# A change to a kernel

A Trainium2 kernel in raw Bass. Each change is traced through the code before it is run; then its result is given, and at the end why.

## The inputs

From the reference program:

~~~python
kernel_name = 'mk_flamingo_gated_d2_seqx_r8_10b4d6'
~~~

The reference program's inputs, by name, type and shape:

~~~text
x: float32 [4, 256, 256]
ctx_1024: float32 [4, 1601, 128]
mask_BxS2_bf1: bool [4, 1601]
g_xattn: float32 [2]
g_ffn: float32 [2]
L0_xattn_Wq: float32 [256, 256]
L0_xattn_bq: float32 [256]
L0_xattn_Wk: float32 [128, 256]
L0_xattn_bk: float32 [256]
L0_xattn_Wv: float32 [128, 256]
L0_xattn_bv: float32 [256]
L0_xattn_Wkv_dca: float32 [128, 512]
L0_xattn_bkv_dca: float32 [512]
L0_xattn_qn_w: float32 [16]
L0_xattn_qn_b: float32 [16]
L0_xattn_kn_w: float32 [16]
L0_xattn_kn_b: float32 [16]
L0_xattn_kn_dca_w: float32 [16]
L0_xattn_kn_dca_b: float32 [16]
L0_xattn_Wo: float32 [256, 256]
L0_xattn_bo: float32 [256]
L0_ffn_sw1: float32 [128, 256]
L0_ffn_swg: float32 [128, 256]
L0_ffn_sw2: float32 [256, 128]
L0_ffn_rw1: float32 [16, 128, 64]
L0_ffn_rwg: float32 [16, 128, 64]
L0_ffn_rw2: float32 [16, 64, 128]
L0_ffn_Wg: float32 [16, 256]
L0_ffn_Wdown: float32 [64, 256]
L0_ffn_Wup: float32 [256, 64]
L0_ffn_biases: float32 [16]
L1_xattn_Wq: float32 [256, 2048]
L1_xattn_Wk: float32 [128, 1024]
L1_xattn_Wv: float32 [128, 1024]
L1_xattn_Wo: float32 [2048, 256]
L1_ffn_W_up: float32 [1024, 256]
L1_ffn_W_gate: float32 [1024, 256]
L1_ffn_W_down: float32 [256, 1024]
~~~

## The kernel

This version passes the check below. Parts that the changes do not touch are left out, as marked.

~~~python
from contextlib import ExitStack
import concourse.bass as bass
from concourse import mybir
F32 = mybir.dt.float32
BF16 = mybir.dt.bfloat16
U8 = mybir.dt.uint8
ALU = mybir.AluOpType
# ... lines 8 to 13 stand in the diff
TAIL = S2 - 12 * 128
TMAIN = NMAIN - 12 * 128
H = 16
NT = B * S // 128
E = 16
SCALE1 = 1.0 / float(128.0 ** 0.5)
NEG = 1e30
INS = ["x", "ctxT", "ctxk", "mrow", "mcol", "mtail", "gates", "wk0", "wv0", "wo0", "bo0", "prm",
       "sw1T", "swgT", "sw2T", "rw1T", "rwgT", "rw2T", "WgT", "WdT", "WuT", "bias_e",
       "wqT1", "wkT1", "wvT1", "wo1", "wup", "wgate", "wdown", "ident", "seld", "rsel"]
class Lane:
    def __init__(self, eng, sem):
        self.eng, self.sem, self.n, self.seen = eng, sem, 0, {}
    def wait(self, *after):
        for t in after:
            if t is None:
                continue
            if isinstance(t, list):
                self.wait(*t)
                continue
            sem, v = t
            if self.seen.get(id(sem), 0) < v:
                self.seen[id(sem)] = v
                self.eng.wait_ge(sem, v)
    def do(self, f, *after, sig=True):
        self.wait(*after)
        ins = f()
        if not sig:
            return None
        self.n += 1
        ins.then_inc(self.sem, 1)
        return (self.sem, self.n)
    def last(self):
        return (self.sem, self.n) if self.n else None
def program(nc, a, out):
    root = ExitStack()
    with root:
        def sem(name):
            return root.enter_context(nc.semaphore(name))
        engines = (("pe", nc.tensor), ("dve", nc.vector), ("act", nc.scalar), ("pool", nc.gpsimd), ("sp", nc.sync))
        pe, dve, act, pool, sp = (Lane(e, sem("s_" + n)) for n, e in engines)
        V, T, A, G = nc.vector, nc.tensor, nc.scalar, nc.gpsimd
        nd = [0]
        def sb(name, shape, dt=F32, stack=root):
            return stack.enter_context(nc.sbuf_tensor(name, shape, dt))
        def load(dst, src, *after, lane=None):
            nd[0] += 1
            s = sem(f"d{nd[0]}")
            lane = lane or sp
            lane.wait(*after)
            eng = nc.sync if lane is sp else nc.gpsimd
            eng.dma_start(dst, src).then_inc(s, 16)
            return (s, 16)
        class Counted:
            def __init__(self, name):
                self.s, self.n = sem(name), 0
            def start(self, dst, src, *after):
                sp.wait(*after)
                self.n += 16
                nc.sync.dma_start(dst, src).then_inc(self.s, 16)
                return (self.s, self.n)
        def mm(out_, lhsT, rhs, *after, start=True, stop=True, sig=True):
            return pe.do(lambda: T.matmul(out_, lhsT, rhs, start=start, stop=stop, skip_group_check=True),
                         *after, sig=sig)
        def tp(out_, in_, idn, *after, sig=True):
            return pe.do(lambda: T.transpose(out_, in_, idn), *after, sig=sig)
        def barrier():
# ... lines 81 to 93 stand in the diff
        gat = sb("gat", [128, 4])
        tg = sb("tg", [128, 4])
        cst = sb("cst", [128, 4])
        bns = sb("bns", [128, NT, 6])
        mv = sb("mv", [128, NT, 2])
        rst = sb("rst", [128, NT])
        rsq = sb("rsq", [128, NT])
        xn = sb("xn", [128, 2, D])
        t_x = load(x_sb[:, :, :], a["x"].rearrange("(t p) d -> p t d", p=128))
        t_id = load(idn[:, :], a["ident"])
        t_g = load(gat[:, :], a["gates"].partition_broadcast(128))
        t_c0 = pool.do(lambda: G.memset(cst[:, 0:1], 1e-5))
        t_c1 = pool.do(lambda: G.memset(cst[:, 1:2], 1e-6))
        t_tg = act.do(lambda: A.activation(tg[:, :], gat[:, :], ACT.Tanh), t_g)
        x_tok = [t_x] * NT
        def layernorm_T():
            t = None
            for i in range(NT):
                t1 = dve.do(lambda i=i: V.bn_stats(bns[:, i, :], x_sb[:, i, :]), x_tok[i])
                t = dve.do(lambda i=i: V.bn_aggr(mv[:, i, :], bns[:, i, :]), t1)
            t = act.do(lambda: A.activation(rsq[:, :], mv[:, :, 1], ACT.Sqrt, bias=cst[:, 0:1]), t, t_c0)
            tr = dve.do(lambda: V.reciprocal(rst[:, :], rsq[:, :]), t)
            done, xf = [], [None, None]
            for i in range(NT):
                k = i % 2
                t = dve.do(lambda i=i, k=k: V.tensor_scalar(xn[:, k, :], x_sb[:, i, :], mv[:, i, 0:1], rst[:, i:i + 1],
                                                       ALU.subtract, ALU.mult), tr, xf[k])
                tp(MB[k][:, 0:128], xn[:, k, 0:128], idn[:, :], t, t_id, MBf[k], sig=False)
                xf[k] = tp(MB[k][:, 128:256], xn[:, k, 128:256], idn[:, :])
                MBf[k] = act.do(lambda i=i, k=k: A.copy(xnT[:, :, i * 128:(i + 1) * 128],
                                                   MB[k][:, 0:256].rearrange("p (c n) -> p c n", c=2)), xf[k])
# ... lines 125 to 154 stand in the diff
        oT = sb("oT", [128, 512], F32, L0)
        rec = sb("rec", [128, 16], F32, L0)
        on = sb("on", [128, 16, 16], F32, L0)
        oc = sb("oc", [128, 2, D], F32, L0)
# ... lines 159 to 336 stand in the diff
                mi[0] += 1
# ... lines 338 to 411 stand in the diff
            yield
            if qd < 3:
# ... lines 414 to 465 stand in the diff
        F0 = ExitStack()
        w1 = sb("w1", [128, 2, 2, 128], F32, F0)
        w2 = sb("w2", [128, D], F32, F0)
        wg_ = sb("wg_", [128, 2, E], F32, F0)
        wd_ = sb("wd_", [128, 2, 128], F32, F0)
        wu_ = sb("wu_", [128, D], F32, F0)
        be = sb("be", [128, E], F32, F0)
        rwf = sb("rwf", [128, 2, E * 128], F32, F0)
# ... lines 474 to 485 left out
        wT = sb("wT", [128, B * S], BF16, F0)
# ... lines 487 to 505 left out
        xnt = layernorm_T()
        bf = [None] * 8
        bf[4], bf[5] = MBf
# ... lines 509 to 515 left out
        lg = BANKS[6][:, 0:NT * E].rearrange("p (t e) -> p t e", e=E)
        tpr = act.do(lambda: A.activation(pr[:, :, :], lg, ACT.Sigmoid), t)
        bf[6] = tpr
        t = dve.do(lambda: V.tensor_tensor(pb[:, :, :], pr[:, :, :], be[:, :].unsqueeze(1).to_broadcast([128, NT, E]),
                                           ALU.add), tpr, l_be)
        for i in range(NT):
            t1 = dve.do(lambda i=i: V.max(m8[:, i, :], pb[:, i, :]), t)
            t2 = dve.do(lambda i=i: V.match_replace(pw[:, i, :], m8[:, i, :], pb[:, i, :], -3e38), t1)
        t = dve.do(lambda: V.tensor_tensor(pb[:, :, :], pb[:, :, :], pw[:, :, :], ALU.not_equal), t2)
        t = dve.do(lambda: V.tensor_tensor(pr[:, :, :], pb[:, :, :], pr[:, :, :], ALU.mult), t)
        t = dve.do(lambda: V.tensor_reduce(sm[:, :], pr[:, :, :], AX.X, ALU.add), t)
        t = dve.do(lambda: V.reciprocal(smr[:, :], sm[:, :]), t)
        t = dve.do(lambda: V.scalar_tensor_tensor(out=pw[:, :, :], in0=pr[:, :, :], scalar=2.5,
                                                  in1=smr[:, :].unsqueeze(2).to_broadcast([128, NT, E]),
                                                  op0=ALU.mult, op1=ALU.mult), t)
        t0 = dve.do(lambda: V.memset(pw3[:, :, 3, :], 0.0))
        hb = sb("hb", [128, 2, NT, E], BF16, F0)
        t1 = dve.do(lambda: V.tensor_copy(hb[:, 0, :, :], pw[:, :, :]), t)
        t = dve.do(lambda: V.tensor_copy(pw3[:, :, 0, :], hb[:, 0, :, :]), t1)
        t = dve.do(lambda: V.tensor_tensor(pw[:, :, :], pw[:, :, :], pw3[:, :, 0, :], ALU.subtract), t)
        t = dve.do(lambda: V.tensor_copy(hb[:, 1, :, :], pw[:, :, :]), t)
        t = dve.do(lambda: V.tensor_copy(pw3[:, :, 1, :], hb[:, 1, :, :]), t)
        t = dve.do(lambda: V.tensor_tensor(pw3[:, :, 2, :], pw[:, :, :], pw3[:, :, 1, :], ALU.subtract), t)
        t_wz = pool.do(lambda: G.memset(wT[:, :], 0.0))
        for half in range(2):
# ... lines 541 to 547 stand in the diff
        hsf = [None]
        acf = [None]
        for ch in range(2):
            tok = slice(512 * ch, 512 * ch + 512)
            for m in range(2):
                for c in range(2):
                    t = mm(BANKS[m], w1[:, c, m, :], xnT[:, c, tok], *l_w1, bf[m], start=(c == 0), stop=(c == 1),
                           sig=(c == 1))
            tr = act.do(lambda: A.activation(rr[:, 0, :], BANKS[1], ACT.Relu), t, HX["rr"][0])
            bf[1] = tr
            bf[0] = t1 = dve.do(lambda: V.tensor_tensor(tt_[:, 0, :], BANKS[0], rr[:, 0, :], ALU.mult), tr)
            t_hs = dve.do(lambda: V.tensor_tensor(hsh[:, :], tt_[:, 0, :], rr[:, 0, :], ALU.mult), t1, hsf[0])
            HX["rr"][0] = t_hs
            for c in range(2):
                t = mm(BANKS[2], wd_[:, c, :], xnT[:, c, tok], l_wd, bf[2], start=(c == 0), stop=(c == 1), sig=(c == 1))
            bf[2] = t = act.do(lambda: A.copy(xlX[:, :], BANKS[2]), t, t_sel, xlf[0])
            t = dve.do(lambda: V.tensor_copy(xlH[:, :], xlX[:, :]), t)
            t_xl = xlf[0] = dve.do(lambda ch=ch: V.scalar_tensor_tensor(
                out=xl[:, ch, :], in0=xlH[:, :], scalar=amk[:, 9:10], in1=xlX[:, :], op0=ALU.mult, op1=ALU.add), t, l_am)
            down = []
            for e in range(E + 1):
                if e < E:
                    k = e % 2
                    g1, g2, g3 = 3 * k, 3 * k + 1, 3 * k + 2
                    for m, gb in ((1, g2), (0, g1)):
                        mm(BANKS[gb], rwh[:, m, 128 * e:128 * e + 128], xl[:, ch, :], t_xl, t_rh, bf[gb], start=True,
# ... lines 574 to 580 left out
                    t2 = act.do(lambda k=k: A.activation(r2[:, k, :], rr[:, k, :], ACT.Square), t1)
# ... lines 582 to 593 left out
            for i in range(4):
                tk = 4 * ch + i
# ... lines 596 to 602 left out
        MBf[0], MBf[1] = bf[4], bf[5]
# ... lines 604 to 634 left out
        xnt = layernorm_T()
        bf = [None] * 8
        bf[4], bf[5] = MBf
        t_ct = []
        for b in range(B):
# ... lines 640 to 642 left out
            th = act.do(lambda b=b, k=k: A.copy(cth[:, b, :], ctf[:, k, :]), l_cf[b])
# ... lines 644 to 648 left out
            tk = []
            for m, kk in ((128, slice(0, 12)), (TAIL, slice(12, 13))):
                th = act.do(lambda: A.copy(ckh[0:m, b, kk, :], ckf[0:m, k, kk, :]), lk)
# ... lines 652 to 690 left out
        MBf = [None, None]
        mask_tok = {}
        l_m8 = [None]
        NG = B * 8
# ... lines 695 to 699 left out
        rowtok = {}
# ... lines 701 to 704 left out
        def qproj(g):
# ... lines 706 to 712 left out
            t1 = act.do(lambda: A.copy(qh[:, r, :], PJ), t, qf[r])
# ... lines 714 to 718 left out
        def max1(g):
            b, r, par = g // 8, g % 3, g % 2
            if g % 8 == 0:
                mask_load(b)
            last = None
            for u in range(4):
                lhs = qh[:, r, 128 * u:128 * u + 128]
                for c in range(3):
# ... lines 727 to 729 left out
                    last = MBf[i] = dve.do(lambda u=u, c=c, i=i: V.tensor_tensor_reduce(
# ... lines 731 to 762 left out
        def scores1(g, kt):
            b, r, par = g // 8, g % 3, g % 2
# ... lines 765 to 779 left out
            th = act.do(lambda: A.copy(Ph[k][0:n, :], P1[k][0:n, :]), te, phf[k])
            if kt == 1:
                k0, te0 = hist[-1][0], hist[-1][3]
# ... lines 783 to 788 left out
        def rest1(s_):
            k, n, th, te, tad = hist[s_]
# ... lines 791 to 806 left out
        hist, accd, pvt = [], {}, {}
# ... lines 808 to 846 left out
        for _ in max1(0):
            pass
        NS = NG * NKT
        mg = og = iter(())
        for s_ in range(NS + LAG + 1):
# ... lines 852 to 870 left out
        for _ in og:
            pass
        for _ in out1(NG - 1):
# ... lines 874 to 905 left out
        for i in range(3):
            t1 = dve.do(lambda i=i: V.tensor_scalar(qa[:, :], wr[i][:, :], hs_[:, i:i + 1], None, ALU.is_gt), t_hp, t_qb)
            t2 = dve.do(lambda i=i: V.tensor_scalar(qb_[:, :], wr[i][:, :], sc2[:, i:i + 1], None, ALU.is_lt), t_hn, t_qb)
            t_qb = pool.do(lambda i=i: G.tensor_tensor(tw[i][:, :], qa[:, :], qb_[:, :], ALU.subtract), t1, t2)
            t_tw.append(t_qb)
        xnt = layernorm_T()
        bf = [None] * 8
        bf[4], bf[5] = MBf
# ... lines 914 to 959 left out
        sp.wait(stores)
# ... lines 961 to 965 left out
    def kt(w, c=2):
# ... lines 967 to 982 left out
    rsel = z((128, 4, 4, 128), np.float32)
# ... lines 984 to 991 left out
    prm = np.stack([col(f(g + "kn_w")), col(f(g + "kn_b")), col(f(g + "kn_dca_w")), col(f(g + "kn_dca_b")),
                    col(f(g + "qn_w")), col(f(g + "qn_b")), fz, fz, ind, ahl, om, od], 1)
# ... lines 994 to 997 left out
    ctx = f("ctx_1024")
# ... lines 999 to 1037 left out
~~~

## The check

Each version is built for the chip and then run in the instruction-level simulator with its race detector on. The run must end, and the outputs must be finite and agree with the reference within bounds. A version can fail by a data race, a semaphore race, a deadlock, NaN or inf, wrong values, a read of memory that it has not written, or a refusal by the build. The simulator fills memory that was never written with NaN and refuses most reads of bytes that still belong to an earlier tile.

## Change 1, to the kernel above

~~~diff
--- before.py
+++ after.py
@@ -8,6 +8,7 @@
 ACT = mybir.ActivationFunctionType
 AX = mybir.AxisListType
 B, S, D, KD = 4, 256, 256, 128
+PR0 = [1, 1, 1, 2]
 S2, NDCA = 1601, 16
 NMAIN = S2 - NDCA
 NKT = 13
@@ -81,13 +82,11 @@
             ts = [l.last() for l in (pe, dve, act, pool)]
             for l in (pe, dve, act, pool, sp):
                 l.wait(ts)
-        ST = [root.enter_context(nc.psum_tensor(f"ST{i}", [128, 1024], F32)) for i in range(2)]
-        MB = [root.enter_context(nc.psum_tensor(f"MB{i}", [128, 512], F32)) for i in range(2)]
-        PV = root.enter_context(nc.psum_tensor("PV", [128, 512], F32))
-        MI = root.enter_context(nc.psum_tensor("MI", [128, 512], F32))
-        HB = [ST[0][:, 0:512], ST[0][:, 512:1024], ST[1][:, 0:512], ST[1][:, 512:1024]]
-        BANKS = HB + [MB[0][:, :], MB[1][:, :], PV[:, :], MI[:, :]]
-        HBf, MBf, PVf, MIf = [None] * 4, [None] * 2, [None], [None]
+        BK = [root.enter_context(nc.psum_tensor(f"BK{i}", [128, 512], F32)) for i in range(8)]
+        BANKS = [b_[:, :] for b_ in BK]
+        MB = [BK[4], BK[5]]
+        MI = BK[7]
+        MBf = [None, None]
         x_sb = sb("x_sb", [128, NT, D])
         idn = sb("idn", [128, 128])
         xnT = sb("xnT", [128, 2, B * S])
@@ -125,30 +124,27 @@
                 done.append(MBf[k])
             return done
         L0 = ExitStack()
-        ctxT = sb("ctxT", [128, B, S2], F32, L0)
-        kst = sb("kst", [128, 8, S2], BF16, L0)
-        va = sb("va", [128, NKT, H, 32], F32, L0)
-        vd = sb("vd", [128, H, 32], F32, L0)
-        kc = sb("kc", [128, NKT + 1, D], F32, L0)
+        ctxT = sb("ctxT", [128, 2, S2], F32, L0)
+        kst = sb("kst", [128, 2, 8, S2], BF16, L0)
+        va = sb("va", [128, 2, NKT, H, 17], F32, L0)
+        vd = sb("vd", [128, 2, H, 17], F32, L0)
+        kc = sb("kc", [128, NKT + 3, D], F32, L0)
         wk = sb("wk", [128, 7, D], F32, L0)
-        wkc = sb("wkc", [128, 7, D], F32, L0)
         wv = sb("wv", [128, 4, D], F32, L0)
         wo = sb("wo", [128, 2, D], F32, L0)
         bo = sb("bo", [128, D], F32, L0)
         prm = sb("prm", [128, 12], F32, L0)
-        Q = sb("Q", [128, 8, 512], BF16, L0)
-        sq = sb("sq", [128, 6, D], F32, L0)
-        ss = sb("ss", [128, NKT + 1, H], F32, L0)
-        sr = sb("sr", [128, NKT + 1, H], F32, L0)
-        sd = sb("sd", [128, NKT + 1, H], F32, L0)
+        Q = sb("Q", [128, 2, 8, 512], BF16, L0)
+        sq = sb("sq", [128, 8, D], F32, L0)
+        ss = sb("ss", [128, NKT + 3, H], F32, L0)
         Xt = sb("Xt", [128, 2, 512], F32, L0)
-        kth = sb("kth", [128, 2, S2], BF16, L0)
-        ktl = sb("ktl", [128, 2, S2], BF16, L0)
+        kth = sb("kth", [128, S2], BF16, L0)
+        ktl = sb("ktl", [128, S2], BF16, L0)
         qth = sb("qth", [128, 512], BF16, L0)
         qtl = sb("qtl", [128, 512], BF16, L0)
-        rsf = sb("rsf", [128, 16, 128], F32, L0)
         rsb = sb("rsb", [128, 4, 4, 128], BF16, L0)
-        P0 = [sb(f"P0_{i}", [128, 1024], F32, L0) for i in range(3)]
+        NP = 6
+        P0 = [sb(f"P0_{i}", [128, 512], F32, L0) for i in range(NP)]
         mxp = sb("mxp", [128, 2, 8, 4], F32, L0)
         mmx = sb("mmx", [128, 2, 16], F32, L0)
         mneg = sb("mneg", [16, 2, 128], BF16, L0)
@@ -159,178 +155,201 @@
         ocT = sb("ocT", [128, 2, S], F32, L0)
         yo = sb("yo", [128, D], F32, L0)
         wsum = sb("wsum", [128, 112], F32, L0)
+        rsf = sq[:, :, :].rearrange("p a (b n) -> p (a b) n", n=128)
         t_wk = load(wk[:, :, :], a["wk0"])
+        t_ctx = {0: load(ctxT[:, 0, :], a["ctxT"][0])}
         t_wv = load(wv[:, :, :], a["wv0"])
-        t_rs = load(rsf[:, :, :], a["rsel"])
-        t_rsb = pool.do(lambda: G.tensor_copy(rsb[:, :, :, :].rearrange("p a b n -> p (a b) n"), rsf[:, :, :]), t_rs)
         t_prm = load(prm[:, :], a["prm"])
-        t_ctx = [load(ctxT[:, b, :], a["ctxT"][b]) for b in range(B)]
+        t_rs = load(rsf, a["rsel"])
+        t_ctx[1] = load(ctxT[:, 1, :], a["ctxT"][1])
         t_wo = load(wo[:, :, :], a["wo0"])
         t_bo = load(bo[:, :], a["bo0"].partition_broadcast(128))
-        t_q0 = pool.do(lambda: G.memset(Q[:, :, :], 0.0))
-        t_va = pool.do(lambda: G.memset(va[:, :, :, :], 0.0))
-        t_vd = pool.do(lambda: G.memset(vd[:, :, :], 0.0))
-        t_va1 = pool.do(lambda: G.memset(va[:, 0:12, :, 16:17], 1.0), t_va)
-        t_va2 = pool.do(lambda: G.memset(va[0:TMAIN, 12, :, 16:17], 1.0), t_va)
-        t_vone = dve.do(lambda: V.tensor_scalar(vd[0:TAIL, :, 16:17], va[0:TAIL, 0, :, 16:17], prm[0:TAIL, 8:9], None,
-                                                ALU.mult), t_va1, t_vd, t_prm)
-        t = dve.do(lambda: V.tensor_reduce(wsum[:, :], wk[:, :, :].rearrange("p a (h d) -> p (a h) d", d=16),
-                                           AX.X, ALU.add), t_wk)
+        wk3 = wk[:, :, :].rearrange("p a (h d) -> p (a h) d", d=16)
+        t = dve.do(lambda: V.tensor_reduce(wsum[:, :], wk3, AX.X, ALU.add), t_wk)
         t_wkc = dve.do(lambda: V.scalar_tensor_tensor(
-            out=wkc[:, :, :].rearrange("p a (h d) -> p (a h) d", d=16),
-            in0=wsum[:, :].unsqueeze(2).to_broadcast([128, 112, 16]), scalar=-1.0 / 16,
-            in1=wk[:, :, :].rearrange("p a (h d) -> p (a h) d", d=16), op0=ALU.mult, op1=ALU.add), t)
+            out=wk3, in0=wsum[:, :].unsqueeze(2).to_broadcast([128, 112, 16]), scalar=-1.0 / 16, in1=wk3,
+            op0=ALU.mult, op1=ALU.add), t)
+        t_rsb = act.do(lambda: A.copy(rsb[:, :, :, :].rearrange("p a b n -> p (a b) n"), rsf), t_rs)
+        t_va = []
+        for i in range(2):
+            t_va.append(pool.do(lambda: G.memset(va[:, i, 0:12, :, 16:17], 1.0)))
+            t = pool.do(lambda: G.memset(va[:, i, 12, :, :], 0.0))
+            t_va.append(pool.do(lambda: G.memset(va[0:TMAIN, i, 12, :, 16:17], 1.0), t))
+        t_q0 = pool.do(lambda: G.memset(Q[:, :, :, :], 0.0))
+        t_ss = pool.do(lambda: G.memset(ss[:, :, :], 16.0))
+        t_pv0 = dve.do(lambda: V.memset(BK[6][:, :], 0.0))
+        t_vone = []
+        for i in range(2):
+            t_vone.append(dve.do(lambda: V.tensor_scalar(vd[0:TAIL, i, :, 16:17], va[0:TAIL, i, 0, :, 16:17],
+                                                         prm[0:TAIL, 8:9], None, ALU.mult), t_va, t_prm))
         xnt = layernorm_T()
         def grp(ap):
             return ap.rearrange("p (h d) -> p h d", d=16)
-        state = {"kt": None, "qt": None, "kst": [None], "Q": [None], "va": None, "X": [None, None], "Hh": [None, None], "xi": 0, "bi": 0}
-        def nb():
-            state["bi"] += 1
-            return (state["bi"] - 1) % 4
-        def rstd_heads(lo, hi, n, after, sqfree):
-            t = after
-            for c in range(lo, hi, 6):
-                e = min(hi, c + 6)
-                t1 = act.do(lambda c=c, e=e: A.activation(sq[0:n, 0:e - c, :], kc[0:n, c:e, :], ACT.Square), t, sqfree)
-                sqfree = dve.do(lambda c=c, e=e: V.tensor_reduce(
-                    ss[0:n, c:e, :], sq[0:n, 0:e - c, :].rearrange("p k (h d) -> p k h d", d=16),
-                    AX.X, ALU.add), t1)
-            t1 = act.do(lambda: A.activation(sr[0:n, lo:hi, :], ss[0:n, lo:hi, :], ACT.Sqrt, scale=1.0 / 16,
-                                             bias=cst[0:n, 1:2]), sqfree, t_c1)
-            t1 = dve.do(lambda: V.reciprocal(sd[0:n, lo:hi, :], sr[0:n, lo:hi, :]), t1)
-            v = kc[0:n, lo:hi, :].rearrange("p k (h d) -> p (k h) d", d=16)
-            return dve.do(lambda: V.tensor_tensor(v, v, sd[0:n, lo:hi, :].rearrange("p k h -> p (k h)").unsqueeze(2)
-                                                  .to_broadcast([n, (hi - lo) * 16, 16]), ALU.mult), t1), sqfree
-        def split(bank, fill, n, wcol, hi, lo, after):
-            i = state["xi"] % 2
-            state["xi"] += 1
-            tx = act.do(lambda: A.activation(Xt[:, i, 0:n], bank, ACT.Identity, scale=prm[:, wcol:wcol + 1],
-                                             bias=prm[:, wcol + 1:wcol + 2]), fill, t_prm, state["X"][i])
-            th = dve.do(lambda: V.tensor_copy(hi, Xt[:, i, 0:n]), tx, after)
-            state["X"][i] = tl = dve.do(lambda: V.tensor_tensor(lo, Xt[:, i, 0:n], hi, ALU.subtract), th)
-            return tx, tl
-        def prep(b):
-            free_kst, free_va, free_Q = state["kst"], state["va"], state["Q"]
-            kct = []
+        fr = {"bank": {}, "X": [None, None], "xi": 0, "bi": 0, "sq": [t_rsb, t_rsb], "si": 0, "kt": None, "qt": None,
+              "kc": None, "kcq": None, "ss": t_ss, "kst": [None, None], "va": [None, None], "Q": [None, None],
+              "ctx": [None, None], "PV": t_pv0}
+        ktok, qtok, vtok, rowtok0 = {}, {}, {}, {}
+        def prep(b, banks):
+            par = b % 2
+            if b >= 2:
+                t_ctx[b] = load(ctxT[:, par, :], a["ctxT"][b], fr["ctx"][par])
+            def bank():
+                i = banks[fr["bi"] % len(banks)]
+                fr["bi"] += 1
+                return i, BK[i], fr["bank"].get(i)
+            def stats(lo, hi, n, t):
+                k = fr["si"] % 2
+                fr["si"] += 1
+                s4 = sq[0:n, 4 * k:4 * k + hi - lo, :]
+                t1 = act.do(lambda: A.activation(s4, kc[0:n, lo:hi, :], ACT.Square), t, fr["sq"][k])
+                yield
+                fr["sq"][k] = dve.do(lambda: V.tensor_reduce(
+                    ss[0:n, lo:hi, :], s4.rearrange("p k (h d) -> p k h d", d=16), AX.X, ALU.add), t1, fr["ss"])
+                return fr["sq"][k]
+            st = []
             for kt in range(NKT + 1):
                 n = 128 if kt < 12 else TAIL
                 k0 = min(kt, 12) * 128
                 w = 1 if kt == NKT else 0
-                i = nb()
-                mm(HB[i][0:n, 0:256], ctxT[:, b, k0:k0 + n], wkc[:, w, :], t_ctx[b], t_wkc, HBf[i], sig=False)
-                t = mm(HB[i][0:n, 256:512], ctxT[:, b, k0:k0 + n], wv[:, w, :], t_wv)
-                kct.append(dve.do(lambda n=n, kt=kt, i=i, w=w: V.tensor_tensor(
-                    kc[0:n, kt, :], HB[i][0:n, 0:256], wkc[0:n, 4 + w, :], ALU.add), t, free_kst))
+                i, bk, bf_ = bank()
+                mm(bk[0:n, 0:256], ctxT[:, par, k0:k0 + n], wk[:, w, :], t_ctx[b], t_wkc, bf_, sig=False)
+                t = fr["ctx"][par] = mm(bk[0:n, 256:512], ctxT[:, par, k0:k0 + n], wv[:, w, :], t_wv)
+                tk = dve.do(lambda: V.tensor_tensor(kc[0:n, kt, :], bk[0:n, 0:256], wk[0:n, 4 + w, :], ALU.add), t,
+                            fr["kc"])
                 if kt < NKT:
-                    m = min(n, 128 if kt < 12 else TMAIN)
-                    HBf[i] = dve.do(lambda m=m, kt=kt, i=i: V.tensor_tensor(
-                        va[0:m, kt, :, 0:16], grp(HB[i][0:m, 256:512]), grp(wv[0:m, 2, :]), ALU.add),
-                        t_va1, t_va2, free_va)
+                    m = 128 if kt < 12 else TMAIN
+                    tv = dve.do(lambda: V.tensor_tensor(va[0:m, par, kt, :, 0:16], grp(bk[0:m, 256:512]),
+                                                        grp(wv[0:m, 2, :]), ALU.add), t_va, fr["va"][par])
+                    fr["bank"][i] = tv
                 else:
-                    tv = dve.do(lambda n=n, i=i: V.tensor_tensor(vd[0:n, :, 0:16], grp(HB[i][0:n, 256:512]),
-                                                            grp(wv[0:n, 3, :]), ALU.add), t_vone, free_va)
-                    HBf[i] = dve.do(lambda n=n: V.tensor_scalar(vd[0:n, :, 0:16], vd[0:n, :, 0:16], prm[0:n, 8:9], None,
-                                                           ALU.mult), tv)
-            vtok = HBf[i]
-            t_k12, sf = rstd_heads(0, 12, 128, kct[11], state.get("sq"))
-            t_k14, sf = rstd_heads(12, 14, TAIL, kct[13], sf)
-            free_kt = state["kt"]
-            halves = []
+                    tv = dve.do(lambda: V.tensor_tensor(vd[0:n, par, :, 0:16], grp(bk[0:n, 256:512]),
+                                                        grp(wv[0:n, 3, :]), ALU.add), t_vone, fr["va"][par])
+                    fr["bank"][i] = tv
+                    tv = dve.do(lambda: V.tensor_scalar(vd[0:n, par, :, 0:16], vd[0:n, par, :, 0:16], prm[0:n, 8:9],
+                                                        None, ALU.mult), tv)
+                if kt in (3, 7, 11):
+                    st.append((yield from stats(kt - 3, kt + 1, 128, tk)))
+                elif kt == NKT:
+                    st.append((yield from stats(12, 14, TAIL, tk)))
+                yield
+            vtok[b] = tv
+            for t2 in range(2):
+                i, bk, bf_ = bank()
+                tok = b * S + t2 * 128
+                mm(bk[:, 0:256], xnT[:, 0, tok:tok + 128], wk[:, 2, :], bf_, xnt, start=True, stop=False, sig=False)
+                t = mm(bk[:, 0:256], xnT[:, 1, tok:tok + 128], wk[:, 3, :], start=False, stop=True)
+                fr["bank"][i] = t = dve.do(lambda: V.tensor_tensor(kc[:, 14 + t2, :], bk[:, 0:256], wk[:, 6, :],
+                                                                   ALU.add), t, fr["kcq"])
+                yield
+            st.append((yield from stats(14, 16, 128, t)))
+            yield
+            t = act.do(lambda: A.activation(ss[:, :, :], ss[:, :, :], ACT.Sqrt, scale=1.0 / 16, bias=cst[:, 1:2]), st,
+                       t_c1)
+            t_r = dve.do(lambda: V.reciprocal(ss[:, :, :], ss[:, :, :]), t)
+            yield
+            def scaled(lo, hi, n):
+                v = kc[0:n, lo:hi, :].rearrange("p k (h d) -> p (k h) d", d=16)
+                return pool.do(lambda: G.tensor_tensor(
+                    v, v, ss[0:n, lo:hi, :].rearrange("p k h -> p (k h)").unsqueeze(2)
+                    .to_broadcast([n, (hi - lo) * 16, 16]), ALU.mult), t_r)
+            tq = scaled(14, 16, 128)
+            tks = [scaled(0, 4, 128), scaled(4, 8, 128), scaled(8, 12, 128)]
+            tke = fr["ss"] = scaled(12, 14, TAIL)
+            yield
+            def split(bk, i, fill, n, wcol, hi, lo, after):
+                k = fr["xi"] % 2
+                fr["xi"] += 1
+                fr["bank"][i] = tx = act.do(lambda: A.activation(
+                    Xt[:, k, 0:n], bk, ACT.Identity, scale=prm[:, wcol:wcol + 1], bias=prm[:, wcol + 1:wcol + 2]), fill,
+                    t_prm, fr["X"][k])
+                yield
+                th = dve.do(lambda: V.tensor_copy(hi, Xt[:, k, 0:n]), tx, after)
+                eng, ob = (pool, G) if n > 100 else (dve, V)
+                fr["X"][k] = eng.do(lambda: ob.tensor_tensor(lo, Xt[:, k, 0:n], hi, ALU.subtract), th)
+                return fr["X"][k]
+            i, bk, bf_ = bank()
+            for j in range(4):
+                fill = tp(bk[:, 128 * j:128 * j + 128], kc[:, 14 + j % 2, 128 * (j // 2):128 * (j // 2) + 128], idn[:, :],
+                          tq, t_id, bf_, sig=(j == 3))
+            fr["kcq"] = fill
+            tqs = yield from split(bk[:, :], i, fill, 512, 4, qth[:, :], qtl[:, :], fr["qt"])
+            yield
             for hf_ in range(2):
                 cs = slice(128 * hf_, 128 * hf_ + 128)
+                ht = []
                 for c in range(3):
-                    i = nb()
+                    i, bk, bf_ = bank()
                     for j in range(4):
-                        fill = tp(HB[i][:, 128 * j:128 * j + 128], kc[:, 4 * c + j, cs], idn[:, :], t_k12, t_id, HBf[i],
+                        fill = tp(bk[:, 128 * j:128 * j + 128], kc[:, 4 * c + j, cs], idn[:, :], tks[c], t_id, bf_,
                                   sig=(j == 3))
                     w_ = slice(512 * c, 512 * c + 512)
-                    HBf[i], t = split(HB[i], fill, 512, 0, kth[:, hf_, w_], ktl[:, hf_, w_], free_kt)
-                i = nb()
-                fill = tp(HB[i][:, 0:TAIL], kc[0:TAIL, 12, cs], idn[0:TAIL, 0:TAIL], t_k14, HBf[i])
+                    ht.append((yield from split(bk[:, :], i, fill, 512, 0, kth[:, w_], ktl[:, w_], fr["kt"])))
+                i, bk, bf_ = bank()
+                tp(bk[:, 0:TAIL], kc[0:TAIL, 12, cs], idn[0:TAIL, 0:TAIL], tke, bf_)
+                fill = fr["kc"] = tp(bk[:, 128:128 + TAIL], kc[0:TAIL, 13, cs], idn[0:TAIL, 0:TAIL])
                 w_ = slice(1536, NMAIN)
-                HBf[i], t = split(HB[i][:, 0:TMAIN], fill, TMAIN, 0, kth[:, hf_, w_], ktl[:, hf_, w_], free_kt)
-                i = nb()
-                fill = tp(HB[i][:, 0:TAIL], kc[0:TAIL, 13, cs], idn[0:TAIL, 0:TAIL], HBf[i])
+                ht.append((yield from split(bk[:, 0:TMAIN], i, fill, TMAIN, 0, kth[:, w_], ktl[:, w_], fr["kt"])))
                 w_ = slice(NMAIN, S2)
-                HBf[i], t = split(HB[i][:, TMAIN:TAIL], fill, NDCA, 2, kth[:, hf_, w_], ktl[:, hf_, w_], free_kt)
-                halves.append(t)
-            ktok = []
-            for p in range(8):
-                for c in range(4):
-                    i = nb()
-                    w_ = slice(512 * c, min(512 * c + 512, S2))
-                    n = w_.stop - w_.start
-                    mm(HB[i][:, 0:n], rsb[:, p % 4, 0, :], kth[:, p // 4, w_], halves[p // 4], t_rsb, HBf[i], start=True,
-                       stop=False, sig=False)
-                    t = mm(HB[i][:, 0:n], rsb[:, p % 4, 1, :], ktl[:, p // 4, w_], start=False, stop=True)
-                    parts = [(0, 512, 10)] if c < 3 else [(0, TMAIN, 10), (TMAIN, TAIL, 11)]
-                    for lo, hi, oc_ in parts:
-                        o = kst[:, p, 512 * c + lo:512 * c + hi]
-                        if c % 2:
-                            t1 = dve.do(lambda o=o, i=i, lo=lo, hi=hi, oc_=oc_: V.tensor_scalar(
-                                o, HB[i][:, lo:hi], prm[:, oc_:oc_ + 1], None, ALU.add), t, free_kst)
-                        else:
-                            t1 = act.do(lambda o=o, i=i, lo=lo, hi=hi, oc_=oc_: A.activation(
-                                o, HB[i][:, lo:hi], ACT.Identity, bias=prm[:, oc_:oc_ + 1]), t, free_kst)
-                    HBf[i] = t1
-                    if c == 2:
-                        ta = t1
-                ktok.append([ta, t1])
-            state["kt"] = t
-            t_kc_free = fill
-            qt_ = []
-            for t2 in range(2):
-                i = nb()
-                tok = b * S + t2 * 128
-                mm(HB[i][:, 0:256], xnT[:, 0, tok:tok + 128], wkc[:, 2, :], HBf[i], xnt, start=True, stop=False,
-                   sig=False)
-                t = mm(HB[i][:, 0:256], xnT[:, 1, tok:tok + 128], wkc[:, 3, :], start=False, stop=True)
-                HBf[i] = dve.do(lambda i=i, t2=t2: V.tensor_tensor(kc[:, t2, :], HB[i][:, 0:256], wkc[:, 6, :], ALU.add),
-                                t, t_kc_free)
-                qt_.append(HBf[i])
-            t_q, sf = rstd_heads(0, 2, 128, qt_[1], sf)
-            state["sq"] = sf
-            i = nb()
-            for j in range(4):
-                fill = tp(HB[i][:, 128 * j:128 * j + 128], kc[:, j % 2, 128 * (j // 2):128 * (j // 2) + 128], idn[:, :],
-                          t_q, HBf[i], sig=(j == 3))
-            HBf[i], tq_ = split(HB[i], fill, 512, 4, qth[:, :], qtl[:, :], state["qt"])
-            qtok = []
-            for pp in range(4):
-                i = nb()
-                for j in range(2):
-                    p = 2 * pp + j
-                    w_ = slice(256 * (p // 4), 256 * (p // 4) + 256)
-                    o = HB[i][:, 256 * j:256 * j + 256]
-                    mm(o, rsb[:, p % 4, 2, :], qth[:, w_], tq_, HBf[i], start=True, stop=False, sig=False)
-                    t = mm(o, rsb[:, p % 4, 3, :], qtl[:, w_], start=False, stop=True)
-                act.do(lambda i=i, pp=pp: A.copy(Q[0:64, 2 * pp:2 * pp + 2, 0:256],
-                                                 HB[i][0:64, :].rearrange("p (a n) -> p a n", a=2)),
-                       t, free_Q, t_q0, sig=False)
-                HBf[i] = t1 = act.do(lambda i=i, pp=pp: A.copy(Q[64:128, 2 * pp:2 * pp + 2, 256:512],
-                                                          HB[i][64:128, :].rearrange("p (a n) -> p a n", a=2)))
-                qtok.append(t1)
-            state["qt"] = t
-            state["kst"] = [fill]
-            return ktok, vtok, qtok
+                ht.append((yield from split(bk[:, 128 + TMAIN:128 + TAIL], i, fill, NDCA, 2, kth[:, w_], ktl[:, w_],
+                                            fr["kt"])))
+                yield
+                for p in range(4 * hf_, 4 * hf_ + 4):
+                    if p % 2 == 0:
+                        i, bk, bf_ = bank()
+                        for j in range(2):
+                            w_ = slice(256 * hf_, 256 * hf_ + 256)
+                            o = bk[:, 256 * j:256 * j + 256]
+                            mm(o, rsb[:, (p + j) % 4, 2, :], qth[:, w_], tqs, t_rsb, bf_, start=True, stop=False,
+                               sig=False)
+                            t = mm(o, rsb[:, (p + j) % 4, 3, :], qtl[:, w_], start=False, stop=True)
+                        fr["qt"] = t
+                        act.do(lambda: A.copy(Q[0:64, par, p:p + 2, 0:256],
+                                              bk[0:64, :].rearrange("p (a n) -> p a n", a=2)), t, fr["Q"][par], t_q0,
+                               sig=False)
+                        fr["bank"][i] = qtok[b, p // 2] = act.do(lambda: A.copy(
+                            Q[64:128, par, p:p + 2, 256:512], bk[64:128, :].rearrange("p (a n) -> p a n", a=2)))
+                        yield
+                    two = []
+                    for c in range(4):
+                        i, bk, bf_ = bank()
+                        w_ = slice(512 * c, min(512 * c + 512, S2))
+                        n = w_.stop - w_.start
+                        mm(bk[:, 0:n], rsb[:, p % 4, 0, :], kth[:, w_], ht, bf_, start=True, stop=False, sig=False)
+                        t = mm(bk[:, 0:n], rsb[:, p % 4, 1, :], ktl[:, w_], start=False, stop=True)
+                        for lo, hi, col in ([(0, 512, 10)] if c < 3 else [(0, TMAIN, 10), (TMAIN, TAIL, 11)]):
+                            o = kst[:, par, p, 512 * c + lo:512 * c + hi]
+                            if c == 3 or (c == 1 and p % 2):
+                                t1 = dve.do(lambda: V.tensor_scalar(o, bk[:, lo:hi], prm[:, col:col + 1], None,
+                                                                    ALU.add), t, fr["kst"][par])
+                            else:
+                                t1 = act.do(lambda: A.activation(o, bk[:, lo:hi], ACT.Identity,
+                                                                 bias=prm[:, col:col + 1]), t, fr["kst"][par])
+                        fr["bank"][i] = t1
+                        two.append(t1)
+                        if c == 3:
+                            ktok[b, p] = two
+                        yield
+                fr["kt"] = t
         rows = [Counted("s_row0"), Counted("s_row1")]
         bnc = [Counted("s_bn0"), Counted("s_bn1")]
         rowd = [nc.dram_tensor(f"rowd{i}", (16, 128), BF16, kind="Internal").ap() for i in range(2)]
         mi = [0]
         mnf = [None, None]
         mpf = [None, None]
-        def max0(qd, ktok, qtok, res):
-            g = res["g"] % 2
+        def max0(b, qd, need):
+            gi = 4 * b + qd
+            g, par = gi % 2, b % 2
+            need(b, 2 * qd + 1)
             last = None
             for u in range(8):
                 r, p, q2 = u // 4, 2 * qd + (u // 2) % 2, u % 2
-                lhs = Q[:, p, 256 * r + 128 * q2:256 * r + 128 * q2 + 128]
+                lhs = Q[:, par, p, 256 * r + 128 * q2:256 * r + 128 * q2 + 128]
                 for c in range(3):
                     i = mi[0] % 2
                     mi[0] += 1
-                    t = mm(MB[i][:, :], lhs, kst[:, p, 512 * c:512 * c + 512], MBf[i], ktok[p], qtok[qd])
-                    last = MBf[i] = dve.do(lambda u=u, c=c, i=i: V.tensor_reduce(mxp[:, g, u, c:c + 1], MB[i][:, :],
-                                                                             AX.X, ALU.max), t, mpf[g])
+                    t = mm(MB[i][:, :], lhs, kst[:, par, p, 512 * c:512 * c + 512], MBf[i], ktok[b, p], qtok[b, qd])
+                    last = MBf[i] = dve.do(lambda: V.tensor_reduce(mxp[:, g, u, c:c + 1], MB[i][:, :], AX.X, ALU.max),
+                                           t, mpf[g])
                     yield
             for r in range(2):
                 i = mi[0] % 2
@@ -338,74 +357,81 @@
                 for v in range(4):
                     p, q2 = 2 * qd + v // 2, v % 2
                     t = mm(MB[i][:, TAIL * v:TAIL * v + TAIL],
-                           Q[:, p, 256 * r + 128 * q2:256 * r + 128 * q2 + 128], kst[:, p, 1536:S2], MBf[i],
+                           Q[:, par, p, 256 * r + 128 * q2:256 * r + 128 * q2 + 128], kst[:, par, p, 1536:S2], MBf[i],
                            sig=(v == 3))
                 mb = MB[i][:, 0:4 * TAIL].rearrange("p (v n) -> p v n", v=4)
-                dve.do(lambda r=r, mb=mb: V.tensor_reduce(mxp[:, g, 4 * r:4 * r + 4, 3], mb[:, :, 0:TMAIN], AX.X,
-                                                          ALU.max), t, sig=False)
-                last = MBf[i] = dve.do(lambda r=r, mb=mb: V.tensor_reduce(mmx[:, g, 8 * r + 4:8 * r + 8],
-                                                                     mb[:, :, TMAIN:TAIL], AX.X, ALU.max), mnf[g])
+                dve.do(lambda: V.tensor_reduce(mxp[:, g, 4 * r:4 * r + 4, 3], mb[:, :, 0:TMAIN], AX.X, ALU.max), t,
+                       sig=False)
+                last = MBf[i] = dve.do(lambda: V.tensor_reduce(mmx[:, g, 8 * r + 4:8 * r + 8], mb[:, :, TMAIN:TAIL],
+                                                               AX.X, ALU.max), mnf[g])
                 yield
+            tq_ = t
             mpf[g] = t = dve.do(lambda: V.tensor_reduce(
                 mmx[:, g, :].rearrange("p (r k v) -> p r k v", r=2, k=2)[:, :, 0, :],
                 mxp[:, g, :, :].rearrange("p (r v) c -> p r v c", r=2), AX.X, ALU.max), last)
-            t = tp(MI[0:16, 0:128], mmx[:, g, :], idn[:, :], t, MIf[0])
-            MIf[0] = t = dve.do(lambda: V.tensor_scalar(mneg[:, g, :], MI[0:16, 0:128], -1.0, None, ALU.mult), t, mnf[g])
-            yield
-            tw_ = bnc[g].start(rowd[g], mneg[:, g, :], t)
+            yield
+            t = tp(BK[7][0:16, 0:128], mmx[:, g, :], idn[:, :], t, fr["bank"].get(7))
+            fr["bank"][7] = t = dve.do(lambda: V.tensor_scalar(mneg[:, g, :], BK[7][0:16, 0:128], -1.0, None, ALU.mult),
+                                       t, mnf[g])
+            mnf[g] = tw_ = bnc[g].start(rowd[g], mneg[:, g, :], t)
             for r in range(2):
-                tr = rows[g].start(Q[64 * r + 48:64 * r + 50, 2 * qd:2 * qd + 2, 256 * r:256 * r + 256],
-                                   rowd[g][8 * r:8 * r + 8, :].rearrange("(k p t) n -> k p (t n)", k=2, p=2), tw_,
-                                   pe.last())
-            mnf[g] = tw_
-            res["row"] = tr
-            yield
-        p0f = [None] * 3
+                rowtok0[b, qd] = rows[g].start(
+                    Q[64 * r + 48:64 * r + 50, par, 2 * qd:2 * qd + 2, 256 * r:256 * r + 256],
+                    rowd[g][8 * r:8 * r + 8, :].rearrange("(k p t) n -> k p (t n)", k=2, p=2), tw_, tq_)
+            yield
+        S0 = [BK[0], BK[1], BK[2]]
+        p0f = [None] * NP
         stc = [0]
         pc = [0]
-        def attn0(b, qd, rowtok, ktok, vtok, side, rate):
-            hist = []
-            for kt in range(NKT + 1):
-                if kt < NKT:
-                    n = 128 if kt < 12 else TAIL
-                    i = stc[0] % 2
-                    stc[0] += 1
-                    for j in range(2):
-                        t = mm(ST[i][0:n, 512 * j:512 * j + 512], kst[:, 2 * qd + j, 128 * kt:128 * kt + n],
-                               Q[:, 2 * qd + j, :], rowtok, HBf[2 * i], HBf[2 * i + 1], sig=(j == 1))
-                    k = pc[0] % 3
-                    pc[0] += 1
-                    te = act.do(lambda i=i, n=n, k=k: A.activation(P0[k][0:n, :], ST[i][0:n, :], ACT.Exp, scale=0.25),
-                                t, p0f[k])
-                    HBf[2 * i] = HBf[2 * i + 1] = te
-                    hist.append((k, n, te))
-                for _ in range(rate):
-                    next(side, None)
-                if kt >= 1:
-                    kp = kt - 1
-                    k, n, te = hist[kp]
-                    for j in range(4):
-                        t = mm(PV[32 * j:32 * j + 32, 0:256], va[0:n, kp, 4 * qd + j, :],
-                               P0[k][0:n, 256 * j:256 * j + 256], te, vtok, PVf[0], start=(kp == 0),
-                               stop=(kp == NKT - 1), sig=(j == 3))
-                    if kp == NKT - 1:
-                        for j in range(4):
-                            t = mm(PV[32 * j:32 * j + 32, 256:512], vd[0:n, 4 * qd + j, :],
-                                   P0[k][0:n, 256 * j:256 * j + 256], sig=(j == 3))
+        hist = []
+        def scores0(s_):
+            b, qd, kt = s_ // 52, (s_ // 13) % 4, s_ % 13
+            n = 128 if kt < 12 else TAIL
+            two = []
+            for j in range(2):
+                i = stc[0] % 3
+                stc[0] += 1
+                p = 2 * qd + j
+                t = mm(S0[i][0:n, :], kst[:, b % 2, p, 128 * kt:128 * kt + n], Q[:, b % 2, p, :], rowtok0[b, qd],
+                       fr["bank"].get(i))
+                k = pc[0] % NP
+                pc[0] += 1
+                te = act.do(lambda: A.activation(P0[k][0:n, :], S0[i][0:n, :], ACT.Exp, scale=0.25), t, p0f[k])
+                fr["bank"][i] = te
+                two.append((k, n, te))
+            if s_ % 52 == 51:
+                fr["kst"][b % 2] = fr["Q"][b % 2] = t
+            hist.append(two)
+        def value0(s_):
+            b, qd, kp = s_ // 52, (s_ // 13) % 4, s_ % 13
+            for j in range(4):
+                k, n, te = hist[s_][j // 2]
+                w_ = slice(256 * (j % 2), 256 * (j % 2) + 256)
+                t = mm(BK[6][32 * j:32 * j + 17, 0:256], va[0:n, b % 2, kp, 4 * qd + j, :], P0[k][0:n, w_], te, vtok[b],
+                       fr["PV"], start=(kp == 0), stop=(kp == NKT - 1))
+                p0f[k] = t
+                if kp == NKT - 1 and j % 2 == 1:
+                    for jj in (j - 1, j):
+                        w_ = slice(256 * (jj % 2), 256 * (jj % 2) + 256)
+                        t = mm(BK[6][32 * jj:32 * jj + 17, 256:512], vd[0:n, b % 2, 4 * qd + jj, :], P0[k][0:n, w_])
                     p0f[k] = t
+            if s_ % 52 == 51:
+                fr["va"][b % 2] = t
             return t
         ocf = [None]
         oTf = [None]
         def out0(b, qd, tpv):
-            PVf[0] = t = act.do(lambda: A.copy(oT[:, :], PV[:, :]), tpv, oTf[0])
-            yield
+            fr["PV"] = t = act.do(lambda: A.copy(oT[:, :], BK[6][:, :]), tpv, oTf[0])
+            yield
+            MI_ = BK[7]
             for j in range(4):
-                t2 = tp(MI[:, 128 * j:128 * j + 128], oT[:, 128 * j:128 * j + 128], idn[:, :], t, MIf[0], sig=(j == 3))
+                t2 = tp(MI_[:, 128 * j:128 * j + 128], oT[:, 128 * j:128 * j + 128], idn[:, :], t, fr["bank"].get(7),
+                        sig=(j == 3))
             oTf[0] = t2
-            mv_ = MI[:, :].rearrange("p (g d) -> p g d", d=32)
+            mv_ = MI_[:, :].rearrange("p (g d) -> p g d", d=32)
             tr = dve.do(lambda: V.reciprocal(rec[:, :], mv_[:, :, 16]), t2)
-            MIf[0] = tr = dve.do(lambda: V.tensor_tensor(on[:, :, :], mv_[:, :, 0:16],
-                                                         rec[:, :].unsqueeze(2).to_broadcast([128, 16, 16]), ALU.mult), tr)
+            fr["bank"][7] = tr = dve.do(lambda: V.tensor_tensor(
+                on[:, :, :], mv_[:, :, 0:16], rec[:, :].unsqueeze(2).to_broadcast([128, 16, 16]), ALU.mult), tr)
             ov = on[:, :, :].rearrange("p (k t h) d -> p k t (h d)", k=2, t=2)
             t = dve.do(lambda: V.tensor_tensor(oc[:, :, 64 * qd:64 * qd + 64], ov[:, 0, :, :], ov[:, 1, :, :], ALU.add),
                        tr, ocf[0])
@@ -414,52 +440,67 @@
                 return
             for dt in range(2):
                 for t2 in range(2):
-                    tt = tp(MI[:, 256 * dt + 128 * t2:256 * dt + 128 * t2 + 128], oc[:, t2, 128 * dt:128 * dt + 128],
-                            idn[:, :], t, MIf[0], sig=(dt + t2 == 2))
+                    tt = tp(MI_[:, 256 * dt + 128 * t2:256 * dt + 128 * t2 + 128], oc[:, t2, 128 * dt:128 * dt + 128],
+                            idn[:, :], t, fr["bank"].get(7), sig=(dt + t2 == 2))
             ocf[0] = tt
-            MIf[0] = tc = act.do(lambda: A.copy(ocT[:, :, :].rearrange("p c n -> p (c n)"), MI[:, :]), tt)
+            fr["bank"][7] = tc = act.do(lambda: A.copy(ocT[:, :, :].rearrange("p c n -> p (c n)"), MI_[:, :]), tt)
             yield
             for t2 in range(2):
                 for dt in range(2):
-                    tt = mm(MI[:, 256 * t2:256 * t2 + 256], ocT[:, dt, 128 * t2:128 * t2 + 128], wo[:, dt, :], tc, t_wo,
-                            start=(dt == 0), stop=(dt == 1), sig=(dt == 1))
-            yield
+                    tt = mm(MI_[:, 256 * t2:256 * t2 + 256], ocT[:, dt, 128 * t2:128 * t2 + 128], wo[:, dt, :], tc, t_wo,
+                            fr["bank"].get(7), start=(dt == 0), stop=(dt == 1), sig=(dt == 1))
+            ty = None
             for t2 in range(2):
-                MIf[0] = ty = dve.do(lambda t2=t2: V.tensor_tensor(yo[:, :], MI[:, 256 * t2:256 * t2 + 256], bo[:, :],
-                                                         ALU.add), tt, t_bo, x_tok[2 * b + t2])
-                x_tok[2 * b + t2] = dve.do(lambda t2=t2: V.scalar_tensor_tensor(
-                    out=x_sb[:, 2 * b + t2, :], in0=yo[:, :], scalar=tg[:, 0:1], in1=x_sb[:, 2 * b + t2, :],
-                    op0=ALU.mult, op1=ALU.add), ty, t_tg)
-                if t2 == 0:
-                    dve.wait(x_tok[2 * b])
+                i = 2 * b + t2
+                ty = fr["bank"][7] = dve.do(lambda: V.tensor_tensor(yo[:, :], MI_[:, 256 * t2:256 * t2 + 256], bo[:, :],
+                                                                    ALU.add), tt, t_bo, ty and x_tok[i - 1])
+                x_tok[i] = dve.do(lambda: V.scalar_tensor_tensor(
+                    out=x_sb[:, i, :], in0=yo[:, :], scalar=tg[:, 0:1], in1=x_sb[:, i, :], op0=ALU.mult, op1=ALU.add),
+                    ty, t_tg, xnt)
             yield
         def chain(*gens):
             for g in gens:
                 if g is not None:
                     yield from g
-        gcount = 0
-        pending = None
-        for b in range(B):
-            ktok, vtok, qtok = prep(b)
-            res = {"g": gcount}
-            gcount += 1
-            for _ in max0(0, ktok, qtok, res):
-                pass
-            for qd in range(4):
-                nxt = {"g": gcount}
-                mg = None
-                if qd < 3:
-                    gcount += 1
-                    mg = max0(qd + 1, ktok, qtok, nxt)
-                side = chain(pending, mg)
-                tpv = attn0(b, qd, res["row"], ktok, vtok, side, 3)
-                for _ in side:
-                    pass
-                pending = out0(b, qd, tpv)
-                next(pending)
-                res = nxt
-            state["kst"], state["Q"], state["va"] = [tpv], [tpv], tpv
-        for _ in pending:
+        preps = {0: prep(0, [0, 1, 2, 3, 7])}
+        def need(b, p):
+            while (b, p) not in ktok:
+                next(preps[b])
+        LEAD, LAG0 = 17, 2
+        NS0 = 16 * NKT
+        mxs = chain(*[max0(g // 4, g % 4, need) for g in range(16)])
+        og = iter(())
+        for s_ in range(-LEAD, NS0 + LAG0):
+            kt = s_ % 13
+            b, qd = s_ // 52, (s_ // 13) % 4
+            if s_ >= 0 and s_ < NS0:
+                while (b, qd) not in rowtok0:
+                    next(mxs)
+                if kt == 0 and qd == 0:
+                    for _ in preps[b]:
+                        pass
+                    if b + 1 < B:
+                        preps[b + 1] = prep(b + 1, [3, 7])
+                scores0(s_)
+                for _ in range(PR0[s_ % 4]):
+                    if b + 1 < B:
+                        next(preps[b + 1], None)
+            elif s_ < 0:
+                next(preps[0], None)
+                next(preps[0], None)
+            for _ in range(3 if kt % 13 == 6 else 2):
+                next(mxs, None)
+            if LAG0 <= s_:
+                t = value0(s_ - LAG0)
+                sv = s_ - LAG0
+                if sv % 13 == 12:
+                    for _ in og:
+                        pass
+                    og = out0(sv // 52, (sv // 13) % 4, t)
+                    next(og)
+                else:
+                    next(og, None)
+        for _ in og:
             pass
         L0.close()
         barrier()
@@ -541,7 +582,7 @@
             for i in range(4):
                 tk = 4 * half + i
                 tt = tp(MI[0:64, 128 * i:128 * i + 128], pw3[:, tk, :, :].rearrange("p a e -> p (a e)"), idn[:, :], t, t0,
-                        bf[7], MIf[0], sig=(i == 3))
+                        bf[7], sig=(i == 3))
             bf[7] = t_wT = act.do(lambda half=half: A.copy(wT[0:64, 512 * half:512 * half + 512], MI[0:64, :]), tt, t_wz)
         HX = {"rr": [None, None], "hh": [None, None]}
         xlf = [None]
~~~

### Trace

Step 1. Hunks in order.
- PR0 pacing list added.
- PSUM becomes BK0..BK7; MB=BK4,5; MI=BK7; HBf, PVf and MIf go.
- L0 buffers: ctxT, kst, va, vd and Q get two parities. va/vd are 17 wide, wkc, sr, sd and rsf go, kth/ktl halve, P0 becomes six 512-wide slots.
- rsf aliases sq; wk is centred in place; memsets of va, ss, Q and BK6; prep becomes a generator.
- max0 gets need(), tq_ and rowtok0; attn0 becomes scores0/value0 with lag 2; out0 uses BK7; a new driver loop.
- The router transpose drops MIf.

Step 2. Space. L0 in bytes per partition: ctxT 12808, kst 51232, va 28288, vd 2176, kc 16384, wk 7168, wv 4096, wo 2048, bo 1024, prm 48, Q 16384, sq 8192, ss 1024, Xt 4096, kth+ktl 6404, qth+qtl 2048, rsb 4096, P0 12288, mxp/mmx/mneg 896, oT 2048, rec 64, on 1024, oc 2048, ocT 2048, yo 1024, wsum 448: 189404. Root: 8192+512+8192+48+192+64+64+2048 = 19312. The sum is 208716 against about 212,800, so it fits with about 4,100 to spare. PSUM is eight banks exactly.

Step 3. First writers. rsf is loaded into sq, and `fr["sq"]` starts as `[t_rsb, t_rsb]`, so Square cannot overwrite it early. va slots 0..11 get column 16 by memset and 0:16 by `tv`; slot 12 is zeroed, then ones in 0:TMAIN=49, so rows 49..64 stay zero. ss is set to 16 before Sqrt reads all 128 partitions; rows past 65 of columns 12,13 stay finite and unused. BK6 rows 32j+17..31 are never written by matmul, but `t_pv0` zeroes the bank before `A.copy(oT, BK[6])`. No unwritten read.

Step 4. BK6 accumulation. At kp=12 the vd matmuls use the default start=True, clearing bits for the bank and quadrant. Does that damage columns 0:256? They run at odd j, after the va matmuls of j-1 and j have been issued in order. Only bits are cleared, and that group is finished, as the Trainium skill's PSUM page describes. The next kp=0 waits `fr["PV"]`, set by the `next(og)` right after the last value0.

Step 5. P0 ring. scores0(s) takes two of six slots; value0(s-2) runs in the same trip and sets p0f before scores0(s+1) reuses them. Holds on the first, middle and last trips; the loop ends at NS0+2.

Step 6. Parity reuse. prep(2) is created at s=52, but `fr["va"][0]` is set by value0(51) at s=53. Its first trip writes va slot 0 with a stale None. The last reader of slot 0 is value0(39), and `tv` waits on a PE matmul issued after it, with PE completing in order. Slot 1 at s=53 has reader value0(40), covered likewise; slot 12 and vd come after s=53. kst and Q tokens are set at s=51, earlier. ctxT waits `fr["ctx"]`.

Step 7. Scratch reuse. kth/ktl writes of half 1 wait `fr["kt"]`, set after each half. kc waits the last tail transpose, kc 14/15 wait `fr["kcq"]`, ss waits the last Pool scaling, Xt waits `fr["X"][k]`. The Pool subtract reads Xt and SBUF bf16 only, no PSUM. The row DMA waits `tq_`, the last PE read of those Q rows in max0, and the copies into Q finished before that matmul.

Step 8. Do the generators starve each other? max0 calls need(b,2qd+1). Prep yields 74 times, and ktok[b,1] exists by yield 41. max0 yields 28 times. mxs has taken 35 by s=-1; group 4 first runs at s=37, when prep 1 has had 47 nexts. Group 8 reaches s=91 with prep 2 at 50. From s=104 the `while` supplies one extra next per quarter. No missing generator and no wait on a later instruction.

Step 9. rowd and row semaphores are shared by groups g and g+2. Group 2's bounce is at mxs 84, s=23; PE has waited group 0's rows at s=0 and the bounce follows a PE transpose through DVE. Groups 1 and 3 are at s=9 and s=36, with rows waited at s=13. Ordered; no count can be filled early.

Step 10. Bank 7 is shared by prep, max0 and out0. Most users take the token, write, and replace it before a yield. The tail is different: two splits read one bank with a yield between. Prep makes 61 bank() calls. Prep 1 has its tail at bi 61+20=81, odd, bank 7; yield 30 falls on the second next at s=23. In that same trip mxs 84 is group 2's `tp(BK[7][0:16, 0:128], ...)`. It waits the first tx. The second split reads columns 177:193, disjoint from 0:128, so the values survive.

Step 11. Is that second tx ordered behind the transpose? ACT first executes the exps of scores0(24), which wait for PE matmuls issued after the transpose. PE write to ACT read is therefore ordered. Against DVE's mneg read of bank 7 nothing orders the ACT read: a read-read pair, which the PSUM page counts as a collision if simultaneous. The mneg read is short and starts right after the transpose, while ACT still runs the exps, so overlap is unlikely. The next writer (bi 83) waits `ht`, which holds DVE tokens later than mneg, so the lost token does no harm.

Step 12. Other tails. Half 1 of prep 1: yields 54 and 55 both fall in s=43, with nothing between. Prep 2 tails at bi 142 and 164 use bank 3. Prep 3, bi 203: yield 30 at s=127, kt 10, with no max0 or out0 use of bank 7; bi 225 has both nexts in s=147. Prep 0 uses banks 0 and 2 before scores begin. out0 never falls in a gap.

Step 13. Router transpose: MIf is gone, but barrier() covers the old bank users. Uses of the old PSUM names in the omitted lines cannot be seen.

Step 14. Weighing: waits, shapes, space and values close. The riskiest access is the second tail split of bank 7 at s=24, closed against PE by the exps' wait and left only with a narrow ACT/DVE read-read window. The forecast is a pass, with a bank conflict as the main doubt.

Verdict before the run: it passes the check (chance of passing: 70 in 100).

### Result

The version failed with a data race.

~~~text
PsumBankConflict: PSUM bank conflict (core 0): Activation READ(BK7) and the earlier DVE READ(BK7) both use PSUM bank 7, partitions 0-31, and nothing orders them: the earlier instruction is DVE instruction #236 and engine Activation is only synchronized with DVE instructions through #235.
Prior Instruction I-1450 : DVE TensorScalarPtr wait:S[s_pe]>=315 out=[dt.bfloat16@mneg_set:[[256, 16], [1, 128]]] in=[dt.float32@BK7_set:[[512, 16], [1, 128]], -1] op0=AluOpType.mult reverse0=False op1=AluOpType.bypass reverse1=False apply_transpose=False is_tensor_scalar_addr=False is_scalar_tensor_tensor=False is_tensor_tensor_scan=False negate_second_output=False  update:S[s_dve]++1
Current Instruction I-1475 : ACT Activation wait:S[s_pool]>=31 out=[dt.float32@Xt_set:[[1024, 128], [1, 16]]] in=[dt.float32@BK7_set+177:[[512, 128], [1, 16]], dt.float32@prm_set+3:[[12, 128], [1, 1]], dt.float32@prm_set+2:[[12, 128], [1, 1]], 0] func=ActivationFunctionType.Identity  update:S[s_act]++1
~~~

## Trying a fix

Steps 10 and 11 found this: ACT I-1475, at BK7+177, is the second tail split; DVE I-1450, instruction #236, is the `mneg` read. Both tail reads must be issued before bank 7's token is exposed, so short splits must not yield. Other printed users keep that rule.

~~~diff
--- before.py
+++ after.py
@@ -263,5 +263,6 @@
                     Xt[:, k, 0:n], bk, ACT.Identity, scale=prm[:, wcol:wcol + 1], bias=prm[:, wcol + 1:wcol + 2]), fill,
                     t_prm, fr["X"][k])
-                yield
+                if n > 100:
+                    yield
                 th = dve.do(lambda: V.tensor_copy(hi, Xt[:, k, 0:n]), tx, after)
                 eng, ob = (pool, G) if n > 100 else (dve, V)
~~~

With n = 49 and 16 both tail splits run without a yield, so the bank's token becomes the second ACT read before `max0` or `out0` can take it. Each prep loses four yields, 74 to 70, and runs slightly earlier; bank order, semaphores and space stay. Both Xt slots still wait their own tokens, and all awaited instructions stand earlier. The main doubt is a later race that the early stop hid. Chance of passing: 77 in 100.

The patched version passed the check.

The run confirms the cure: on bank 7, `max0`'s transpose and the read behind it now wait for both tail reads; the version was not run on a chip. Four interleaving points per prep are given up. "Both tail reads must be issued before bank 7's token is exposed" is too strong: a second split that waited for the bank's current token would also be ordered. That wait alone would not keep another generator from overwriting the columns still to be read, as the 512-column transposes of `out0` would if they ran in the gap.

## Why change 1 failed

The PSUM page decides it: two engines may not touch one bank and 32-partition quadrant unordered, and it measured ScalarE read against VectorE read raising `PSUM_COLLISION`, mostly with wrong data. A chip is therefore exposed whenever the reads overlap; their overlap here was not run. Before the change each tail split took its own `nb()` bank, `mneg` read a separate `MI`, and `prep` had no `yield`.

The trace in hindsight. Step 11 went wrong. Step 10 had found the place, and step 11 named the exact pair: "Against DVE's mneg read of bank 7 nothing orders the ACT read". It then set this aside because "overlap is unlikely", assuming that expected duration can stand in for a wait. The missing edge alone decided the result. The second split's wait list, `fill`, `t_prm` and `fr["X"][k]` (here a Pool token), has no DVE token for `mneg`.

Step 14 repeated the slip: "waits ... close" contradicts step 11. The recounts in steps 8 and 10 hold, as does step 11's reading that the PE write was ordered. The patched version passed, so no second fault showed.

To carry over. When a generator reads one PSUM bank twice with a `yield` between and stores its free token after the first read, check whether another generator can use the bank in the gap. An unordered access, read or write, by another engine in the same bank and quadrant is a failure, however short the window looks.
